# A change to a kernel

A Trainium2 kernel in raw Bass. Each change is traced through the code before it is run; then its result is given, and at the end why.

## The inputs

From the reference program:

~~~python
kernel_name = 'mk_xattn_ffn_d2_seqx_r4_72b4b3'
~~~

The reference program's inputs, by name, type and shape:

~~~text
x: float32 [8, 256, 256]
ctx_1024: float32 [8, 256, 256]
fside_Bx16xSxS2_0: float32 [8, 16, 256, 256]
mask_Bx1xSxS2_ik1: int32 [8, 1, 256, 256]
L0_xattn_W: float32 [256, 256]
L0_xattn_b: float32 [256]
L0_ffn_weight: float32 [256, 256]
L1_xattn_Wq: float32 [256, 256]
L1_xattn_Wk: float32 [256, 256]
L1_xattn_Wv: float32 [256, 256]
L1_xattn_Wo: float32 [256, 256]
L1_xattn_W1: float32 [1024, 256]
L1_xattn_b1: float32 [1024]
L1_xattn_W2: float32 [256, 1024]
L1_xattn_b2: float32 [256]
L1_xattn_g1: float32 [256]
L1_xattn_be1: float32 [256]
L1_xattn_g2: float32 [256]
L1_xattn_be2: float32 [256]
L1_ffn_Wr: float32 [256, 8]
L1_ffn_W1: float32 [8, 256, 1024]
L1_ffn_b1: float32 [8, 1024]
L1_ffn_W2: float32 [8, 1024, 256]
L1_ffn_b2: float32 [8, 256]
~~~

## The kernel

This version passes the check below. Parts that the changes do not touch are left out, as marked.

~~~python
from contextlib import ExitStack
import numpy as np
import concourse.bass as bass
from concourse import mybir
ALU = mybir.AluOpType
ACT = mybir.ActivationFunctionType
AX_X = mybir.AxisListType.X
F32 = mybir.dt.float32
F32R = mybir.dt.float32r
BF16 = mybir.dt.bfloat16
FP16 = mybir.dt.float16
I32 = mybir.dt.int32
U32 = mybir.dt.uint32
P = 128
NB, SEQ, D = 8, 256, 256
H, DK = 16, 16
QT = SEQ // P
DC = D // P
FF = 1024
FC = FF // P
NTILE = NB * QT
E = 8
CAP = max(4, -(-NB * SEQ * 2 // E))
ST = CAP // P
PAIRS = H // 2
UNITS = QT * PAIRS
# ... lines 27 to 35 left out
GROUP, SLOTS = 4, 4
A, C = "A", "C"
SEGMENTS = ("A0", "A1", "A2", "C0", "A3", "C1", "A4", "C2", "A5", "C3", "A6", "C4", "A7", "C5", "C6", "C7")
PLACE = {(name[0], int(name[1])): g for g, name in enumerate(SEGMENTS)}
ALL_UNITS = len(SEGMENTS) * UNITS
LAST_SLOT = ALL_UNITS + 3 * UNITS
def slots_of(b):
    a, c = PLACE[A, b] * UNITS, PLACE[C, b] * UNITS
    early, late = a - UNITS, c - UNITS
    at = dict(
        ln_a=early + 1 if b < 3 else early - 4, ln_a_apply=early + 2 if b < 3 else early - 3,
        k_a=early, x_biased=early + 3, q_a=early + 5, q_a_low=early + 6, mask=early + 5, va=early + 7,
        oa=a + 19, wa=(a + 20, a + 21), x1=a + 21, ln_b_apply=a + 22, hb=a + 24, had=(a + 25, a + 26),
        quant=(a + 26, a + 27), qi=a + 29, tern=a + 30, yq=a + 30, x2=a + 31,
        k=(late + 1, late + 2), k_high=late + 2, k_low=late + 3, ln_c=late, ln_c_apply=late + 1, xc=late + 3,
        q=(late + 4, late + 5), q_high=late + 5, q_low=late + 6, v=(late + 8, late + 9), v_copy=late + 9, vc=late + 10,
        xq=late + 8 if b == 0 else PLACE[C, b - 1] * UNITS + 24,
        oc=c + 21, wo=(c + 22, c + 23), y=c + 23, ln_f_apply=c + 24, z=c + 26, yb=c + 25,
        f1=tuple(c + 16 + n for n in (12, 13, 14, 15, 16, 17, 18, 19)),
        f1_copy=tuple(c + 16 + n for n in (13, 15, 17, 19)), gelu=c + 37,
        f2=tuple(c + 32 + n for n in (7, 8, 11, 12, 13, 14, 15, 16)),
        y_ffn=c + 48, ln_g=c + 49, g_scale=c + 50, x3=c + 51, ln_r=c + 53, ln_r_apply=c + 56,
# ... lines 58 to 64 stand in the diff
    if b == 4:
        at.update(f2=tuple(c + 32 + n for n in (11, 12, 12, 13, 13, 14, 15, 16)))
    if b == 6:
        at.update(k=(late + 2, late + 2), k_high=late + 2, k_low=late + 3, xc=late + 5, q=(late + 6, late + 6),
                  q_high=late + 6, q_low=late + 7, v=(late + 8, late + 8), v_copy=late + 8, vc=late + 9)
    if b > 4:
        at.update(f2=tuple(c + 32 + n for n in (7, 7, 8, 8, 9, 9, 10, 10)), y_ffn=c + 42, ln_g=c + 42, g_scale=c + 43,
                  x3=c + 44, ln_r=c + 45, ln_r_apply=c + 46, xr=c + 52, logit=c + 53, logit_copy=c + 53)
    if b > 5:
        at.update(gelu=c + 36)
    if b == 7:
        at.update(xr=c + 47, logit=c + 48, logit_copy=c + 48)
    return at
AT = [slots_of(b) for b in range(NB)]
def wait(eng, sem, value):
    if not (isinstance(value, int) and value <= 0):
        eng.wait_ge(sem, value)
def build(nc, a, out):
    with ExitStack() as ctx:
        def sb(name, shape, dt=F32):
            return ctx.enter_context(nc.sbuf_tensor(name, shape, dt))
        def psum(name, shape=(P, 512), dt=F32):
            return ctx.enter_context(nc.psum_tensor(name, list(shape), dt))
        def sem(name):
            return ctx.enter_context(nc.semaphore(name))
        normed_dram = nc.dram_tensor("normed_dram", [NB * SEQ, D], F32).ap()
        parts_dram = nc.dram_tensor("parts_dram", [2, 2, P, DC, SEQ], F32).ap()
        x_all = sb("x_all", [P, NTILE, D])
        neg_max = sb("neg_max", [P, 4, 2])
        o_inv = sb("o_inv", [P, 2, 8, 1])
        q_amax = sb("q_amax", [P, QT])
        q_scale = sb("q_scale", [P, QT])
        q_inv = sb("q_inv", [P, QT])
        logits = sb("logits", [P, NTILE, E])
        w_b_abs = sb("w_b_abs", [P, DC])
        w_b_scale = sb("w_b_scale", [P, DC])
        w_b_half = sb("w_b_half", [P, DC, 2])
        w_b_row = sb("w_b_row", [P, D])
        cols = sb("cols", [P, 2 * DC + FC])
        rows = sb("rows", [P, 4, D])
# ... lines 105 to 110 stand in the diff
        rstd = {k: sb(f"rstd_{k}", [P, QT]) for k in "ABCFGR"}
        nrm_r = sb("nrm_R", [P, QT, D])
        bits = sb("bits", [P, ROUNDS, CANDS * E], I32)
        moe_f32 = sb("moe_f32", [P, 3 * P + ST + 1 + NTILE + 1])
        comp = sb("comp", [P, ST, 5])
        idx = [sb(f"idx{i}", [P, ST], U32) for i in range(4)]
        gate1 = sb("gate_part", [P, ST])
        gate = [sb(f"gate{i}", [P, ST]) for i in range(4)]
        b1e = sb("b1e", [P, E, FC])
        layer_memory = ExitStack()
        def lay(name, shape, dt=F32):
            return layer_memory.enter_context(nc.sbuf_tensor(name, shape, dt))
        bias_t = lay("bias_t", [P, SLOTS, GROUP, SEQ])
        ctxT = {k: lay(f"ctxT_{k}", [P, DC, SEQ]) for k in (A, C)}
        v_raw = {k: lay(f"v_raw_{k}", [P, QT, D]) for k in (A, C)}
        v_rest = lay("v_rest", [P, QT, D])
        v_parts = [lay(f"v_parts_{k}", [P, QT, H, VW], BF16) for k in range(2)]
        mask_int = lay("mask_int", [P, QT, SEQ], I32)
        mask_add = lay("mask_add", [P, QT, SEQ])
        part_h, part_l = lay("part_h", [P, DC, SEQ], F32R), lay("part_l", [P, DC, SEQ], F32R)
        q_stack, k_stack = {}, {}
        q_stack[0] = lay("q_stack_0", [P, 2, 4, DC, SEQ], F32R)
        k_stack[0] = lay("k_stack_0", [P, 4, DC, SEQ], F32R)
        q_stack[1] = lay("q_stack_1", [P, 2, 4, DC, SEQ], F32R)
# ... lines 135 to 190 left out
        early = sb("early", [P, NTILE, E])
# ... lines 192 to 194 left out
        slot = sb("slot", [P, NTILE, E])
# ... lines 196 to 215 left out
        ps_o = [psum(f"ps_o{i}") for i in range(2)]
        ps_m = [psum(f"ps_m{i}") for i in range(2)]
        ld = {n: sem(f"ld_{n}") for n in ("x0", "x1", "x", "w_b", "rows", "w", "const", "ctxT_A", "ctxT_C", "v_A", "mask",
                                          "bias0", "bias1", "bias2", "bias3", "k_stack", "q_stack", "w1e", "w2e", "b2e", "moe_const")}
        scores_ready = sem("scores_ready")
        neg_ready = sem("neg_ready")
        exp_ready = sem("exp_ready")
        pt_ready = sem("pt_ready")
        hi_ready = sem("hi_ready")
        lo_ready = sem("lo_ready")
        pv_done = sem("pv_done")
        o_copied = sem("o_copied")
        o_add1 = sem("o_add1")
        o_add2 = sem("o_add2")
        o_inv_ready = sem("o_inv_ready")
        o_ready = sem("o_ready")
        ln_bn = {k: sem(f"ln_{k}_bn") for k in "ABCFGR"}
        ln_stats = {k: sem(f"ln_{k}_stats") for k in "ABCFGR"}
        ln_eps = {k: sem(f"ln_{k}_eps") for k in "ABCFGR"}
        ln_rstd = {k: sem(f"ln_{k}_rstd") for k in "ABCFGR"}
        ln_done = {k: sem(f"ln_{k}_done") for k in "ABCFGR"}
        sems = {n: sem(n) for n in (
            "part_h", "part_l", "out_h", "out_l", "q_zero_0", "q_zero_1",
            "x_biased", "qa_T", "mask_ready", "va_step", "va_ready",
            "oa_T", "oa_T_copied", "wa_out", "x1_ready",
            "hb_T", "hb_T_copied", "had_out", "q_step", "q_int_ready", "q_int_T", "q_int_T_copied",
            "tern_out", "yq_ready", "x2_ready",
            "k_out", "v_out", "v_copied", "vc_step", "vc_ready",
            "xc_T", "xc_T_copied", "q_out", "xq_kept",
            "oc_T", "oc_T_copied", "wo_out", "y_ready", "yb_ready",
            "z_T", "z_T_copied", "f1_out", "f1_copied", "gelu_done", "f2_out", "yf_ready",
            "g_scaled", "g_added", "x3_ready", "xr_T", "xr_T_copied", "logit_out", "logit_ready",
            "stored_x", "stored_n", "const_done", "wb_step", "wb_T", "wb_copied",
            "q_capped", "rt_step", "rt_exp", "rank_step", "rank_count", "sel_out", "slot_out", "slots_ready",
            "onehot_ready", "comp_out", "comp_copied", "idx_ready", "gate_step", "gate_ready",
            "gathered", "xg_T", "xT_c0", "xT_ready", "w1_out", "w1_used", "act_done", "hid_ready", "w2_out", "y_added",
            "w1_hi", "w1_lo", "w2_hi", "w2_lo", "xT_hi",
            "y_gated", "scattered", "flag_ready",
        )}
        S = sems
        def wait_apart(eng, *counts):
            counts = [(x, v if isinstance(v, int) else eng.to_reg(v)) for x, v in counts]
            eng.wait_ge(ld["const"], 16 * N_CONST)
            for x, v in counts:
                wait(eng, x, v)
        def pe_transposes(bank, src, idn, last_sem):
            for c in range(DC):
# ... lines 263 to 283 left out
        def norm_c(b):
            return nrm["A"] if b == NB - 1 else nrm["C"]
# ... lines 286 to 289 left out
        def segment(U):
            g, u = divmod(U, UNITS)
            return SEGMENTS[g][0], int(SEGMENTS[g][1]), g, u
        def pe_scores(pe, U):
            kind, b, g, u = segment(U)
            qt = u // PAIRS
            if u == 0:
                pe.wait_ge(ld["k_stack"], (g + 1) * (16 * K_LOADS))
                pe.wait_ge(ld["q_stack"], (g + 1) * (16 * Q_LOADS))
            wait(pe, neg_ready, U - 1)
            for i, h in enumerate(unit_heads(u)):
                c, j = divmod(h // 2, 4)
                ins = nc.tensor.matmul(ps_s[U % 2][:, i * SEQ:(i + 1) * SEQ],
                                       q_stack[g % 2][:, h % 2, j, c, qt * P:(qt + 1) * P],
                                       k_stack[g % 2][:, j, c, :], start=True, stop=True)
            ins.then_inc(scores_ready, 1)
        def pe_prob_transposes(pe, U):
            pe.wait_ge(exp_ready, U + 1)
            wait(pe, lo_ready, U - 1)
            for i in range(2):
                for kb in range(QT):
                    ins = nc.tensor.matmul(ps_t[U % 2][:, (i * QT + kb) * P:(i * QT + kb + 1) * P],
                                           probs[:, U % 2, i, kb * P:(kb + 1) * P], ident[:, :],
                                           start=True, stop=True, is_transpose=True)
            ins.then_inc(pt_ready, 1)
        def pe_values(pe, U):
# ... lines 316 to 319 left out
            if u == 0:
                pe.wait_ge(S["va_ready"] if kind == A else S["vc_ready"], b + 1)
# ... lines 322 to 334 left out
        def pe_prepare_a(pe, t, b):
            if t == AT[b]["q_a"]:
                pe.wait_ge(ln_done["A"], b + 1)
                if b == 1:
                    pe.wait_ge(S["wb_copied"], 2)
                if b > 0:
                    pe.wait_ge(S["part_l"], part_number(A, b, "k"))
# ... lines 342 to 345 left out
                pe_transposes(ps_m[1], nrm["A"], ident, S["qa_T"])
        def pe_rest(pe, t, b):
            at = AT[b]
            if t == at["oa"]:
                wait(pe, o_ready, PLACE[A, b] * 4 + 4)
# ... lines 351 to 353 left out
                if b == 1:
                    pe.wait_ge(S["part_l"], part_number(C, 0, "k") + 1)
# ... lines 356 to 359 left out
                if b == 7:
                    pe.wait_ge(S["part_l"], part_number(C, 6, "k") + 1)
                pe_transposes(ps_m[0], attn, ident, S["oa_T"])
# ... lines 363 to 369 left out
            if t == at["hb"]:
                pe.wait_ge(ln_done["B"], b + 1)
                pe_transposes(ps_m[0], nrm["B"], ident, S["hb_T"])
# ... lines 373 to 379 left out
            if t == at["qi"]:
                pe.wait_ge(S["q_int_ready"], b + 1)
                for c in range(DC):
                    for n in range(QT):
                        ins = nc.tensor.matmul(ps_m0_bf16(c * QT + n), q_int[:, n, c * P:(c + 1) * P],
                                               ident_b[:, :], start=True, stop=True, is_transpose=True)
# ... lines 386 to 390 left out
        def pe_prepare_c(pe, t, b):
            at = AT[b]
            for n in range(2):
                if t == at["k"][n]:
# ... lines 395 to 402 left out
                    ins = pe_features(ps_m[0], ctxT[C], w_k, n)
                    if n == 1:
                        ins.then_inc(S["k_out"], 1)
            if t == at["xc"]:
                pe.wait_ge(ln_done["C"], b + 1)
                if b < 2:
                    pe.wait_ge(S["part_l"], part_number(A, b + 2, "q") + 1)
# ... lines 410 to 413 left out
                pe_transposes(ps_m[1], norm_c(b), ident, S["xc_T"])
# ... lines 415 to 421 left out
            for n in range(2):
                if t == at["v"][n]:
                    if n == 0:
                        pe.wait_ge(S["part_l"], part_number(C, b, "q") + 1)
                    ins = pe_tokens(ps_m[1], ctxT[C], w_v, n)
                    if n == 1:
                        ins.then_inc(S["v_out"], 1)
        def pe_finish(pe, t, b):
            at = AT[b]
            if t == at["oc"]:
                wait(pe, o_ready, PLACE[C, b] * 4 + 4)
                if b == 5:
                    pe.wait_ge(S["part_l"], part_number(C, 7, "k") + 1)
                if b < 5:
                    pe.wait_ge(S["part_l"], part_number(C, b + 1, "k") + 1)
                if b > 5:
                    pe.wait_ge(S["f1_copied"], 4 * b - 1)
                pe_transposes(ps_m[0], attn, ident, S["oc_T"])
# ... lines 440 to 446 left out
            if t == at["z"]:
                pe.wait_ge(ln_done["F"], b + 1)
                pe_transposes(ps_m[0], nrm["F"], ident, S["z_T"])
# ... lines 450 to 470 left out
            for n in range(FC):
                if t == at["f2"][n]:
                    if n == 0:
                        pe.wait_ge(S["gelu_done"], b + 1)
                        if b < 4:
                            pe.wait_ge(S["part_l"], part_number(A, b + 4, "q") + 1)
# ... lines 477 to 486 left out
            if t == at["xr"]:
# ... lines 488 to 494 left out
                pe_transposes(ps_m[1], nrm["R"], ident, S["xr_T"])
# ... lines 496 to 504 left out
        def pe_layers(pe):
            for t in range(-UNITS, LAST_SLOT):
# ... lines 507 to 516 left out
                for b in range(NB):
# ... lines 518 to 529 left out
        nrm_used = {"A": S["qa_T"], "B": S["hb_T"], "C": S["xc_T"], "F": S["z_T"], "G": S["x3_ready"], "R": S["xr_T"]}
        def ve_ln_apply(ve, k, b, src, dst=None):
# ... lines 532 to 534 left out
            for t in range(QT):
                ins = nc.vector.tensor_scalar(dst[:, t, :], src(t), mv[k][:, t, 0:1], rstd[k][:, t:t + 1],
                                              ALU.subtract, ALU.mult)
            ins.then_inc(ln_done[k], 1)
        def xtile(b):
            return lambda t: x_all[:, 2 * b + t, :]
        def xpair(b):
            return x_all[:, 2 * b:2 * b + 2, :]
        def tokens(bank):
            return bank[:, :].rearrange("p (t d) -> p t d", t=QT)
        def ve_neg_scores(ve, U):
            kind, b, g, u = segment(U)
            qt = u // PAIRS
            slot, round_ = u // 2 % SLOTS, u // 2 // SLOTS
            if u == 0 and kind == A:
                ve.wait_ge(S["mask_ready"], b + 1)
            if u % 2 == 0 and kind == C:
                ve.wait_ge(ld[f"bias{slot}"], b * 32 + 16 * (round_ + 1))
            wait(ve, exp_ready, U - 3)
            ve.wait_ge(scores_ready, U + 1)
            for i, h in enumerate(unit_heads(u)):
                add = mask_of(b)[:, qt, :] if kind == A else bias_t[:, slot, h % GROUP, :]
                ins = nc.vector.tensor_tensor_reduce(neg[:, U % 4, i, :], ps_s[U % 2][:, i * SEQ:(i + 1) * SEQ], add,
                                                     -1.0, 3.0e38, ALU.add, ALU.min, neg_max[:, U % 4, i:i + 1])
            ins.then_inc(neg_ready, 1)
        def ve_low_part(ve, U):
            wait(ve, pv_done, U - 3)
            ve.wait_ge(hi_ready, U + 1)
            nc.vector.tensor_tensor(p_lo[:, U % 4, :], ps_t[U % 2][:, :], p_hi[:, U % 4, :],
                                    ALU.subtract).then_inc(lo_ready, 1)
        def ve_part_low(ve, n, src, scale):
            wait(ve, S["out_l"], n * 16)
            ve.wait_ge(S["part_h"], n + 1)
            nc.vector.scalar_tensor_tensor(flat(part_l), src, scale, flat(part_h).bitcast(F32),
                                           ALU.mult, ALU.subtract).then_inc(S["part_l"], 1)
        def ve_prepare_a(ve, t, b):
            at = AT[b]
# ... lines 572 to 577 stand in the diff
                ve_part_low(ve, part_number(A, b, "q"), ps_m[1][:, :], DK ** -0.5)
        def ve_rest(ve, t, b):
            at = AT[b]
            if t == at["x1"]:
                ve.wait_ge(S["x_biased"], b + 1)
                ve.wait_ge(S["wa_out"], b + 1)
                nc.vector.tensor_tensor(xpair(b), tokens(ps_m[0]), xpair(b), ALU.add).then_inc(S["x1_ready"], 1)
                ve.wait_ge(S["x1_ready"], b + 1)
                ve_ln_stats(ve, "B", b, xtile(b))
            if t == at["ln_b_apply"]:
                ve_ln_apply(ve, "B", b, xtile(b))
            if t == at["quant"][0]:
                step = b * 4
                ve.wait_ge(S["had_out"], b + 1)
                nc.vector.tensor_reduce(q_amax[:, :], tokens(ps_m[0]), AX_X,
                                        ALU.max, apply_absolute_value=True).then_inc(S["q_step"], 1)
                ve.wait_ge(S["q_step"], step + 1)
                nc.vector.tensor_scalar(q_scale[:, :], q_amax[:, :], 1e-5, 1.0 / 7.0,
                                        ALU.max, ALU.mult).then_inc(S["q_step"], 1)
                ve.wait_ge(S["q_step"], step + 2)
                nc.vector.reciprocal(q_inv[:, :], q_scale[:, :]).then_inc(S["q_step"], 1)
# ... lines 599 to 618 left out
        def ve_prepare_c(ve, t, b):
# ... lines 620 to 623 left out
            if t == at["ln_c_apply"]:
                if b == NB - 1:
                    ve.wait_ge(S["qa_T"], NB)
# ... lines 627 to 669 left out
        def ve_layers(ve):
            for t in range(-UNITS, LAST_SLOT):
# ... lines 672 to 682 left out
                for b in range(NB):
# ... lines 684 to 686 left out
                for b in range(NB):
# ... lines 688 to 695 left out
        def ac_high_part(ac, U):
            wait(ac, pv_done, U - 3)
            ac.wait_ge(pt_ready, U + 1)
            nc.scalar.activation(p_hi[:, U % 4, :], ps_t[U % 2][:, :], ACT.Copy).then_inc(hi_ready, 1)
        def ac_part_high(ac, n, src, scale):
            wait(ac, S["part_l"], n)
            wait(ac, S["out_h"], n * 16)
            nc.scalar.activation(flat(part_h), src, ACT.Copy, scale=scale).then_inc(S["part_h"], 1)
        def ac_prepare_a(ac, t, b):
            at = AT[b]
            if t == at["k_a"]:
                ac.wait_ge(ld["ctxT_A"], b * 16 + 16)
                ac_part_high(ac, part_number(A, b, "k"), flat(ctxT[A]), 1.0)
            if t == at["q_a"]:
                ac.wait_ge(S["qa_T"], b + 1)
                ac_part_high(ac, part_number(A, b, "q"), ps_m[1][:, :], DK ** -0.5)
# ... lines 712 to 771 left out
        def ac_layers(ac):
            for t in range(-UNITS, LAST_SLOT):
# ... lines 774 to 782 left out
                for b in range(NB):
# ... lines 784 to 790 left out
            po.wait_ge(ln_eps[k], b + 1)
            nc.gpsimd.tensor_tensor(rstd[k][:, :], var_eps[k][:, :], half_neg[:, :], ALU.pow).then_inc(ln_rstd[k], 1)
        def po_split_values(po, k, b, n, step_sem, ready_sem):
            raw = v_raw[k][:, :, :].rearrange("p t (h d) -> p t h d", h=H)
            rest = v_rest[:, :, :].rearrange("p t (h d) -> p t h d", h=H)
            part = [v_parts[PLACE[k, b] % 2][:, :, :, i * DK:(i + 1) * DK] for i in range(3)]
            if n > 0:
                po.wait_ge(step_sem, 4 * b + n)
            for t in range(QT):
                if n == 0:
                    ins = nc.gpsimd.tensor_copy(part[0][:, t], raw[:, t])
                if n == 1:
                    ins = nc.gpsimd.tensor_tensor(rest[:, t], raw[:, t], part[0][:, t], ALU.subtract)
                if n == 2:
                    ins = nc.gpsimd.tensor_copy(part[1][:, t], rest[:, t])
                if n == 3:
                    ins = nc.gpsimd.tensor_tensor(raw[:, t], rest[:, t], part[1][:, t], ALU.subtract)
                if n == 4:
                    ins = nc.gpsimd.tensor_copy(part[2][:, t], raw[:, t])
            ins.then_inc(step_sem if n < 4 else ready_sem, 1)
        def po_prepare_a(po, t, b):
# ... lines 812 to 818 stand in the diff
                nc.gpsimd.tensor_tensor(part_l[:, :, :], ctxT[A][:, :, :], part_h[:, :, :].bitcast(F32),
                                        ALU.subtract).then_inc(S["part_l"], 1)
            if t == at["x_biased"]:
                po.wait_ge(ld["rows"], 16 * 4)
                po.wait_ge(ln_done["A"], b + 1)
                nc.gpsimd.tensor_tensor(xpair(b), xpair(b), rows[:, 0:1, :].to_broadcast([P, QT, D]),
                                        ALU.add).then_inc(S["x_biased"], 1)
            if t == at["mask"]:
                po.wait_ge(ld["mask"], b * 16 + 16)
                wait(po, neg_ready, 0 if b < 2 else PLACE[A, 0 if b == 2 else b - 1] * UNITS + UNITS)
                nc.gpsimd.tensor_scalar(mask_of(b)[:, :, :], mask_int[:, :, :], 0, MASKED,
                                        ALU.is_equal, ALU.mult).then_inc(S["mask_ready"], 1)
            for n in range(5):
                if t == at["va"] + n:
                    if n == 0:
                        po.wait_ge(ld["v_A"], b * 16 + 16)
                        wait(po, pv_done, max(PLACE[A, b] - 1, 0) * UNITS)
                    po_split_values(po, A, b, n, S["va_step"], S["va_ready"])
        def po_rest(po, t, b):
            at = AT[b]
            if t == at["x1"]:
# ... lines 840 to 843 left out
        def po_prepare_c(po, t, b):
# ... lines 845 to 851 left out
            for n in range(5):
                if t == at["vc"] + n:
                    if n == 0:
                        po.wait_ge(S["v_copied"], b + 1)
                        po.wait_ge(pv_done, (PLACE[C, b] - 1) * UNITS)
# ... lines 857 to 879 left out
        def po_o_normalise(po, half):
# ... lines 881 to 883 left out
            nc.gpsimd.tensor_tensor(o_sum[:, i, :, :], o_raw[:, i, :, 0:DK], o_raw[:, i, :, DK:2 * DK],
                                    ALU.add).then_inc(o_add1, 1)
            po.wait_ge(o_add1, half + 1)
            nc.gpsimd.tensor_tensor(o_sum[:, i, :, :], o_sum[:, i, :, :], o_raw[:, i, :, 2 * DK:3 * DK],
                                    ALU.add).then_inc(o_add2, 1)
            po.wait_ge(o_add2, half + 1)
            po.wait_ge(o_inv_ready, half + 1)
            if j == 0 and g > 0:
                before = SEGMENTS[g - 1]
                po.wait_ge(S["oa_T"] if before[0] == A else S["oc_T"], int(before[1]) + 1)
            dst = attn[:, qt, i * P:(i + 1) * P].rearrange("p (h d) -> p h d", h=8)
            nc.gpsimd.tensor_tensor(dst, o_sum[:, i, :, :], o_inv[:, i, :, :].to_broadcast([P, 8, DK]),
                                    ALU.mult).then_inc(o_ready, 1)
        def po_layers(po):
            for t in range(-UNITS, LAST_SLOT):
                if half_at(t) is not None:
                    po_o_normalise(po, half_at(t))
                if t == 0:
                    po_zero_stack(po)
                for b in range(NB):
                    po_prepare_a(po, t, b)
# ... lines 905 to 914 stand in the diff
                ins.then_inc(S["wb_step"], 1)
# ... lines 916 to 921 stand in the diff
                step(nc.vector.tensor_scalar(w_b_half[:, :, 0], w_b_scale[:, :], 0.5, None, ALU.mult))
                step(nc.vector.tensor_scalar(w_b_half[:, :, 1], w_b_scale[:, :], -0.5, None, ALU.mult))
            if s == 1:
                for c in range(DC):
                    step(nc.vector.tensor_scalar(w_b_pos[:, c, :], w_b[:, c, :], w_b_half[:, c, 0:1], None, ALU.is_gt))
                    step(nc.vector.tensor_scalar(w_b_negv[:, c, :], w_b[:, c, :], w_b_half[:, c, 1:2], None, ALU.is_lt))
            if s == 2:
                for c in range(DC):
                    step(nc.vector.tensor_copy(w_b_bc[:, c, :], w_b_scale[:, c:c + 1].to_broadcast([P, P])))
                step(nc.vector.tensor_tensor(w_b_tern[:, :, :], w_b_pos[:, :, :], w_b_negv[:, :, :], ALU.subtract))
        N_START = 11
        def pe_start(pe, s):
            if s != 3:
                return
            pe.wait_ge(S["wb_step"], N_START)
            wait(pe, S["part_l"], 2)
            pe_transposes(ps_m[0], w_b_tern, ident, S["wb_T"])
            for c in range(DC):
                ins = nc.tensor.matmul(ps_m[1][:, c * P:(c + 1) * P], w_b_bc[:, c, :], ident[:, :],
                                       start=True, stop=True)
            ins.then_inc(S["wb_T"], 1)
        def ac_start(ac, s):
            if s != 3:
                return
            ac.wait_ge(S["wb_T"], 2)
# ... lines 947 to 952 stand in the diff
                    ins = nc.gpsimd.memset(v_parts[k][:, t, :, 3 * DK:VW], 1.0)
            ins.then_inc(S["const_done"], 1)
            po.wait_ge(S["const_done"], 2)
        def po_zero_stack(po):
            nc.gpsimd.memset(q_stack[1][:, :, :, :, :].bitcast(F32), 0.0).then_inc(S["q_zero_1"], 1)
        ps_h = [ps_s[0], ps_s[1], ps_t[0]]
        ps_c = ps_t[1]
        def tok(ap):
            return ap[:, :, :].rearrange("p t e -> p (t e)")
        def every_tile(ap):
            return ap[:, :, :].to_broadcast([P, NTILE, E])
        def every_expert(ap):
            return ap[:, :, :].to_broadcast([P, NTILE, E])
        N_ROUTE = 5 + 6
        def ve_route(ve):
            done = [0]
            def step(ins):
                ins.then_inc(S["rt_step"], 1)
                done[0] += 1
                ve.wait_ge(S["rt_step"], done[0])
            ve.wait_ge(ld["moe_const"], 16 * N_MOE_CONST)
            ve.wait_ge(S["logit_ready"], NB)
            step(nc.vector.tensor_reduce(rt_max[:, :, :], logits[:, :, :], AX_X, ALU.max))
            step(nc.vector.tensor_tensor(rt_shift[:, :, :], logits[:, :, :], every_expert(rt_max), ALU.subtract))
# ... lines 977 to 988 left out
            step(nc.vector.tensor_tensor(score_r1[:, :, :], score[:, :, :], info[:, :, :, 2], ALU.subtract))
            step(nc.vector.tensor_copy(info[:, :, :, 3], score_r1[:, :, :]))
            step(nc.vector.tensor_tensor(score_r2[:, :, :], score_r1[:, :, :], info[:, :, :, 3], ALU.subtract))
# ... lines 992 to 1039 left out
        def ve_slots(ve):
# ... lines 1041 to 1052 left out
            step(nc.vector.tensor_tensor(early[:, :, :], ps_m[1][:, 0:P].rearrange("p (t e) -> p t e", e=E),
                                         every_tile(room), ALU.is_lt))
            step(nc.vector.tensor_tensor(tied[:, :, :], early[:, :, :], equal[:, :, :], ALU.mult))
# ... lines 1056 to 1059 left out
            step(nc.vector.tensor_scalar(slot[:, :, :], slot_1[:, :, :], -1.0, None, ALU.add))
            firsts = moe_f32[:, 3 * P:3 * P + ST + 1].rearrange("p (o s) -> p o s", o=1)
            step(nc.vector.tensor_tensor(slot_ge[:, :, :, :].rearrange("p t e s -> p (t e) s"),
                                         slot[:, :, :].rearrange("p t (e o) -> p (t e) o", o=1)
                                         .to_broadcast([P, NTILE * E, ST + 1]),
                                         firsts.to_broadcast([P, NTILE * E, ST + 1]), ALU.is_ge))
            nc.vector.tensor_tensor(in_block[:, :, :, :].rearrange("p t e s -> p (t e) s"),
                                    slot_ge[:, :, :, 0:ST].rearrange("p t e s -> p (t e) s"),
                                    slot_ge[:, :, :, 1:].rearrange("p t e s -> p (t e) s"), ALU.subtract)
            step(nc.vector.tensor_reduce(tok(block_no), slot_ge[:, :, :, 1:ST].rearrange("p t e s -> p (t e) s"),
                                         AX_X, ALU.add))
            nc.vector.scalar_tensor_tensor(tok(place), tok(block_no), -float(P), tok(slot), ALU.mult, ALU.add
# ... lines 1072 to 1100 left out
        def ve_split_tokens(ve, e):
            ve.wait_ge(S["xT_hi"], e + 1)
            for c in range(DC):
                ins = nc.vector.tensor_tensor(xT_l[:, c, :], ps_m[c][:, :], xT_h[:, c, :].bitcast(F32), ALU.subtract)
# ... lines 1105 to 1112 left out
        def ve_expert(ve, e):
            for hc in range(FC):
# ... lines 1115 to 1117 left out
                nc.vector.tensor_tensor(hid_l[:, hc, :], hid_e[:, hc % 4, :], hid_h[:, hc, :].bitcast(F32),
                                        ALU.subtract).then_inc(S["hid_ready"], 1)
# ... lines 1120 to 1133 left out
        def ve_low_w1(ve, e):
            for n in range(4):
                half = slice((n % 2) * 512, (n % 2 + 1) * 512)
                ve.wait_ge(S["w1_hi"], 4 * e + n + 1)
                ins = nc.vector.tensor_tensor(w1_l[:, n // 2, half], w1e[:, n // 2, half],
                                              w1_h[:, n // 2, half].bitcast(F32), ALU.subtract)
# ... lines 1140 to 1148 left out
        def pe_gathered(pe, e):
            pe.wait_ge(S["gathered"], (e + 1) * 16 * ST)
            wait(pe, S["xT_ready"], e)
            for c in range(DC):
                for st in range(ST):
                    ins = nc.tensor.matmul(ps_m[c][:, st * P:(st + 1) * P], xg[:, st, c * P:(c + 1) * P], ident[:, :],
# ... lines 1155 to 1202 left out
        def ac_expert(ac, e):
# ... lines 1204 to 1221 left out
            for i in range(2):
                ac.wait_ge(S["y_added"], 2 * e + i + 1)
                for st in (2 * i, 2 * i + 1):
                    ins = nc.scalar.activation(y_g[:, st, :], y_e[:, st, :], ACT.Copy, scale=gate[e % 4][:, st:st + 1])
# ... lines 1226 to 1234 left out
        def po_low_w1(po, e):
            for n in range(4):
                half = slice((n % 2) * 512, (n % 2 + 1) * 512)
                po.wait_ge(S["w1_hi"], 4 * e + n + 1)
                ins = nc.gpsimd.tensor_tensor(w1_l[:, n // 2, half], w1e[:, n // 2, half],
                                              w1_h[:, n // 2, half].bitcast(F32), ALU.subtract)
            ins.then_inc(S["w1_lo"], 1)
        def po_low_w2(po, e):
            for n in range(4):
                po.wait_ge(S["w2_hi"], 4 * e + n + 1)
                nc.gpsimd.tensor_tensor(w2_l[:, 2 * n:2 * n + 2, :], w2e[:, 2 * n:2 * n + 2, :],
                                        w2_h[:, 2 * n:2 * n + 2, :].bitcast(F32), ALU.subtract).then_inc(S["w2_lo"], 1)
# ... lines 1247 to 1265 left out
        def _(sp):
            def load_a(b):
                if b > 0:
                    sp.wait_ge(S["part_l"], part_number(A, b - 1, "k") + 1)
                sp.dma_start(ctxT[A][:, :, :], a["ctxT"][b]).then_inc(ld["ctxT_A"], 16)
            def load_mask(b):
                wait(sp, S["mask_ready"], b)
                sp.dma_start(mask_int[:, :, :], a["mask"][b]).then_inc(ld["mask"], 16)
            def load_va(b):
                wait(sp, S["va_ready"], b)
                sp.dma_start(v_raw[A][:, :, :], a["ctx"][b]).then_inc(ld["v_A"], 16)
            def load_c(b):
                wait(sp, S["v_out"], b)
                sp.dma_start(ctxT[C][:, :, :], a["ctxT"][b]).then_inc(ld["ctxT_C"], 16)
            def load_bias(b, group):
                slot, round_ = group % SLOTS, group // SLOTS
                if round_ == 1:
                    sp.wait_ge(neg_ready, PLACE[C, b] * UNITS + 2 * slot + 2)
                elif b > 0:
                    sp.wait_ge(neg_ready, PLACE[C, b - 1] * UNITS + UNITS // 2 + 2 * slot + 2)
                qt, quad = divmod(group, H // GROUP)
                sp.dma_start(bias_t[:, slot, :, :], a["bias"][b][:, qt, quad * GROUP:(quad + 1) * GROUP]
                             ).then_inc(ld[f"bias{slot}"], 16)
            def parts_out(kind, b, which):
                n, g = part_number(kind, b, which), PLACE[kind, b]
                if which == "k":
                    wait(sp, ld["k_stack"], g * (16 * K_LOADS))
                else:
                    wait(sp, ld["q_stack"], g * (16 * Q_LOADS))
                sp.wait_ge(S["part_h"], n + 1)
                sp.dma_start(parts_dram["kq".index(which), 0], part_h[:, :, :].bitcast(F32)).then_inc(S["out_h"], 16)
                sp.wait_ge(S["part_l"], n + 1)
                sp.dma_start(parts_dram["kq".index(which), 1], part_l[:, :, :].bitcast(F32)).then_inc(S["out_l"], 16)
            def stack_free(kind, b):
# ... lines 1300 to 1302 left out
                wait(sp, scores_ready, max(g - 1, 0) * UNITS)
            def k_in(kind, b):
                n, buffer = part_number(kind, b, "k"), PLACE[kind, b] % 2
                stack_free(kind, b)
                for i in range(4):
                    if i % 2 == 0:
                        sp.wait_ge(S["out_h" if i == 0 else "out_l"], n * 16 + 16)
                    sp.dma_start(k_stack[buffer][2 * DK * i:2 * DK * (i + 1), :, :, :].bitcast(F32),
                                 parts_dram[0, i // 2].rearrange("(j r) c q -> r j c q", j=4)).then_inc(ld["k_stack"], 16)
            def q_in(kind, b):
                n, buffer = part_number(kind, b, "q"), PLACE[kind, b] % 2
                sp.wait_ge(S[f"q_zero_{buffer}"], 1)
                stack_free(kind, b)
                for i in (0, 2, 1, 3):
                    if i < 2:
                        sp.wait_ge(S["out_h" if i == 0 else "out_l"], n * 16 + 16)
                    for par in range(2):
                        first = 2 * DK * i + DK * par
                        sp.dma_start(q_stack[buffer][first:first + DK, par, :, :, :].bitcast(F32),
                                     parts_dram[1, i % 2].rearrange("(j r) c q -> r j c q", j=4)[DK * par:DK * (par + 1)]
                                     ).then_inc(ld["q_stack"], 16)
            def store_x(f):
                sp.wait_ge(S["x3_ready"], f + 1)
                sp.dma_start(out.rearrange("(b t p) d -> b p t d", p=P, t=QT)[f], xpair(f)).then_inc(S["stored_x"], 16)
            def store_normed(f):
                sp.wait_ge(ln_done["R"], f + 1)
# ... lines 1329 to 1345 stand in the diff
                if t == at["k_low"] + 1:
                    parts_out(C, b, "k")
                    k_in(C, b)
                if t == at["q_low"] + 1:
                    parts_out(C, b, "q")
                    q_in(C, b)
                if t == at["v"][1] + 1 and b + 1 < NB:
                    load_c(b + 1)
            def biases(t, b):
                first = PLACE[C, b] * UNITS
                for slot in range(SLOTS):
                    if b > 0 and t == PLACE[C, b - 1] * UNITS + UNITS // 2 + 2 * slot:
                        load_bias(b, slot)
                    if t == first + 2 * slot:
                        load_bias(b, SLOTS + slot)
            def stores(t, b):
                at = AT[b]
                if t == at["x3"] + 1:
                    store_x(b)
                if t == at["ln_r_apply"] + 1:
                    store_normed(b)
            def slot(t):
                for b in range(NB):
                    prepare_c(t, b)
                    prepare_a(t, b)
                    biases(t, b)
                    stores(t, b)
            sp.dma_start(x_all[:, 0:QT, :], a["x"][0]).then_inc(ld["x0"], 16)
# ... lines 1374 to 1387 stand in the diff
            for t in range(0, UNITS):
                slot(t)
                if t == 8:
                    sp.dma_start(x_all[:, 2 * QT:NTILE, :].rearrange("p (b t) d -> p b t d", t=QT),
                                 a["x"][2:NB].rearrange("b p t d -> p b t d")).then_inc(ld["x"], 16)
                    for dst, src in ((w_o, "w_o"), (w_1, "w_1"), (w_2, "w_2"), (w_r, "w_r")):
                        sp.dma_start(dst[:, :, :], a[src]).then_inc(ld["w"], 16)
                    for group in range(SLOTS):
                        load_bias(0, group)
                    for dst, src, n in ((moe_f32, "moe_f32", 2), (bits, "bits", 3), (b1e, "b1e", 3)):
                        sp.dma_start(dst[:, :] if n == 2 else dst[:, :, :], a[src]).then_inc(ld["moe_const"], 16)
            for t in range(UNITS, LAST_SLOT):
                slot(t)
            sp.wait_ge(S["logit_ready"], NB)
            sp.dma_start(w1e[:, :, :], a["w1e"][0]).then_inc(ld["w1e"], 16)
            sp.dma_start(w2e[:, :, :], a["w2e"][0]).then_inc(ld["w2e"], 16)
            for e in range(E):
                sp.dma_start(b2e[:, e, :], a["b2e"][e:e + 1, :].to_broadcast([P, D])).then_inc(ld["b2e"], 16)
            def next_weights(e):
                sp.wait_ge(S["w1_lo"], e + 1)
                sp.dma_start(w1e[:, :, :], a["w1e"][e + 1]).then_inc(ld["w1e"], 16)
                sp.wait_ge(S["w2_lo"], 4 * e + 4)
                sp.dma_start(w2e[:, :, :], a["w2e"][e + 1]).then_inc(ld["w2e"], 16)
            for e in range(E - 1):
                next_weights(e)
            sp.wait_ge(S["stored_x"], 16 * NB)
            sp.wait_ge(S["stored_n"], 16 * NB)
            sp.wait_ge(S["scattered"], 16 * ST * E)
        @block.tensor
        def _(pe):
            pe.wait_ge(ld["const"], 16 * N_CONST)
            pe_layers(pe)
            pe_threshold(pe)
            pe_slots(pe)
            def first():
                pe_compact(pe, 0)
                pe_compact(pe, 1)
                pe_gathered(pe, 0)
            first()
            for e in range(E):
# ... lines 1428 to 1434 stand in the diff
            ve_slots(ve)
            ve.wait_ge(ld["b2e"], 16 * E)
            ve_first(ve)
            for e in range(E):
# ... lines 1439 to 1444 stand in the diff
            ac_first(ac)
            for e in range(E):
# ... lines 1447 to 1453 stand in the diff
            po.wait_ge(S["stored_n"], 16 * NB)
            po_first(po)
            for e in range(E):
                po_expert(po, e)
N_CONST, N_WEIGHTS, N_MOE_CONST = 2, 9, 3
K_LOADS, Q_LOADS = 4, 8
def kernel(**inputs):
    import concourse.bacc as bacc
    from concourse.bass_utils import run_bass_kernel_spmd
    i = {k: np.asarray(v) for k, v in inputs.items()}
    part = np.arange(P)
    arrays = {
        "x": i["x"],
        "ctx": i["ctx_1024"],
        "ctxT": i["ctx_1024"].transpose(0, 2, 1),
        "bias": i["fside_Bx16xSxS2_0"],
        "mask": i["mask_Bx1xSxS2_ik1"][:, 0],
        "w_a": i["L0_xattn_W"].T,
        "had": hadamard(D),
        "w_b": i["L0_ffn_weight"],
        "w_q": i["L1_xattn_Wq"].T, "w_k": i["L1_xattn_Wk"].T, "w_v": i["L1_xattn_Wv"].T, "w_o": i["L1_xattn_Wo"].T,
# ... lines 1475 to 1481 left out
        "ident": np.eye(P, dtype=np.float32),
# ... lines 1483 to 1491 left out
    out = nc.dram_tensor("out", [NB * SEQ, D], F32, kind="ExternalOutput").ap()
# ... lines 1493 to 1495 left out
    a["mask"] = a["mask"].rearrange(tokens, p=P)
    a["ctxT"] = a["ctxT"].rearrange("b (c p) s -> b p c s", p=P)
# ... lines 1498 to 1504 left out
    return r.results[0]["out"].reshape(NB, SEQ, D)
# ... lines 1506 to 1510 left out
~~~

## The check

Each version is built for the chip and then run in the instruction-level simulator with its race detector on. The run must end, and the outputs must be finite and agree with the reference within bounds. A version can fail by a data race, a semaphore race, a deadlock, NaN or inf, wrong values, a read of memory that it has not written, or a refusal by the build. The simulator fills memory that was never written with NaN and refuses most reads of bytes that still belong to an earlier tile. The race detector takes semaphore waits and drains, with what follows from them, as order. Queue order serves between TensorE's matmuls and transposes, except in the row-tile case below; on another engine it does not order a compute instruction's write after an earlier compute instruction's read, whatever the distance. It also counts as data races, when nothing orders them, two engines on one PSUM bank and 32-partition quadrant, reads included; two matmuls from different row tiles of one tiling mode into one bank and quadrant; and two Pool instructions in which different Q7 cores both read or both write the same 16 partitions, the cores being counted from each operand's start partition. A wait on an engine's compute instruction covers its earlier compute instructions. Most reads of SBUF or PSUM bytes last written under another tensor's name are refused, padding included.

## Change 1, to the kernel above

~~~diff
--- before.py
+++ after.py
@@ -58,7 +58,7 @@
         xr=c + 58, logit=c + 59, logit_copy=c + 59,
     )
     if b == 0:
-        at.update(ln_a=early, ln_a_apply=early + 1)
+        at.update(ln_a=early, ln_a_apply=early + 1, x_biased=early + 15, mask=early + 3, va=early + 4)
     if b in (1, 7):
         at.update(oa=a + 20, wa=(a + 21, a + 22), x1=a + 22, ln_b_apply=a + 23, hb=a + 25, had=(a + 26, a + 27),
                   quant=(a + 27, a + 28), qi=a + 30, tern=a + 31, yq=a + 31, x2=a + 32)
@@ -105,6 +105,7 @@
         ident = sb("ident", [P, P])
         ident_b = sb("ident_b", [P, P], BF16)
         half_neg = sb("half_neg", [P, QT])
+        warm = sb("warm", [P, 2])
         st6 = {k: sb(f"st6_{k}", [P, QT, 6]) for k in "ABCFGR"}
         mv = {k: sb(f"mv_{k}", [P, QT, 2]) for k in "ABCFGR"}
         var_eps = {k: sb(f"var_eps_{k}", [P, QT]) for k in "ABCFGR"}
@@ -572,6 +573,10 @@
             if t == at["ln_a"]:
                 ve.wait_ge(ld[f"x{b}" if b < 2 else "x"], 16)
                 ve_ln_stats(ve, "A", b, xtile(b))
+            if t == at["k_a"] and b == 0:
+                ve.wait_ge(S["part_h"], 1)
+                nc.vector.tensor_tensor(part_l[:, :, :], ctxT[A][:, :, :], part_h[:, :, :].bitcast(F32),
+                                        ALU.subtract).then_inc(S["part_l"], 1)
             if t == at["ln_a_apply"]:
                 ve_ln_apply(ve, "A", b, xtile(b))
             if t == at["q_a_low"]:
@@ -812,7 +817,7 @@
             at = AT[b]
             if t == at["ln_a"]:
                 po_rstd(po, "A", b)
-            if t == at["k_a"]:
+            if t == at["k_a"] and b > 0:
                 n = part_number(A, b, "k")
                 wait(po, S["out_l"], n * 16)
                 po.wait_ge(S["part_h"], n + 1)
@@ -905,10 +910,6 @@
                     po_rest(po, t, b)
                     po_prepare_c(po, t, b)
                     po_finish(po, t, b)
-        def ve_constants(ve):
-            nc.vector.memset(q_stack[0][:, :, :, :, :].bitcast(F32), 0.0).then_inc(S["q_zero_0"], 1)
-            ve.wait_ge(ld["const"], 16 * N_CONST)
-            nc.vector.tensor_copy(ident_b[:, :], ident[:, :])
         def ve_start(ve, s):
             done = [(0, 4, 8)[s] if s < 3 else None]
             def step(ins):
@@ -916,6 +917,8 @@
                 done[0] += 1
                 ve.wait_ge(S["wb_step"], done[0])
             if s == 0:
+                ve.wait_ge(ld["const"], 16 * N_CONST)
+                nc.vector.tensor_copy(ident_b[:, :], ident[:, :])
                 ve.wait_ge(ld["w_b"], 16)
                 step(nc.vector.tensor_reduce(w_b_abs[:, :], w_b[:, :, :], AX_X, ALU.add, apply_absolute_value=True))
                 step(nc.vector.tensor_scalar(w_b_scale[:, :], w_b_abs[:, :], 1.0 / D, 1e-5, ALU.mult, ALU.max))
@@ -947,6 +950,7 @@
             nc.scalar.copy(w_b_ternT[:, :, :].rearrange("p c q -> p (c q)"), ps_m[0][:, :]).then_inc(S["wb_copied"], 1)
             nc.scalar.copy(w_b_row[:, :], ps_m[1][:, 0:D]).then_inc(S["wb_copied"], 1)
         def po_start(po):
+            nc.gpsimd.memset(q_stack[0][:, :, :, :, :].bitcast(F32), 0.0).then_inc(S["q_zero_0"], 1)
             nc.gpsimd.memset(half_neg[:, :], -0.5).then_inc(S["const_done"], 1)
             for k in range(2):
                 for t in range(QT):
@@ -1329,17 +1333,17 @@
                 sp.dma_start(normed_dram.rearrange("(b t p) d -> b p t d", p=P, t=QT)[f], nrm["R"][:, :, :]).then_inc(S["stored_n"], 16)
             def prepare_a(t, b):
                 at = AT[b]
-                if t == at["k_a"] + 1:
+                if b > 0 and t == at["k_a"] + 1:
                     parts_out(A, b, "k")
                     k_in(A, b)
                     if b + 1 < NB:
                         load_a(b + 1)
-                if t == at["q_a"] + 2:
+                if b > 0 and t == at["q_a"] + 2:
                     parts_out(A, b, "q")
                     q_in(A, b)
-                if t == at["mask"] + 2 and b + 1 < NB:
+                if t == max(at["mask"] + 2, 0) and b + 1 < NB:
                     load_mask(b + 1)
-                if t == at["va"] + 5 and b + 1 < NB:
+                if t == max(at["va"] + 5, 0) and b + 1 < NB:
                     load_va(b + 1)
             def prepare_c(t, b):
                 at = AT[b]
@@ -1374,14 +1378,17 @@
             load_a(0)
             for dst, src in ((cols, "cols"), (ident, "ident")):
                 sp.dma_start(dst[:, :], a[src]).then_inc(ld["const"], 16)
+            parts_out(A, 0, "k")
             load_mask(0)
             load_va(0)
+            k_in(A, 0)
+            parts_out(A, 0, "q")
+            load_a(1)
             sp.dma_start(w_b[:, :, :], a["w_b"]).then_inc(ld["w_b"], 16)
+            q_in(A, 0)
+            sp.dma_start(x_all[:, QT:2 * QT, :], a["x"][1]).then_inc(ld["x1"], 16)
             for n in range(4):
                 sp.dma_start(rows[:, n, :], a["rows"][n:n + 1, :].to_broadcast([P, D])).then_inc(ld["rows"], 16)
-            sp.dma_start(x_all[:, QT:2 * QT, :], a["x"][1]).then_inc(ld["x1"], 16)
-            for t in range(-UNITS, 0):
-                slot(t)
             for dst, src in ((w_a, "w_a"), (had, "had"), (w_k, "w_k"), (w_v, "w_v"), (w_q, "w_q")):
                 sp.dma_start(dst[:, :, :], a[src]).then_inc(ld["w"], 16)
             load_c(0)
@@ -1428,7 +1435,6 @@
                 pe_expert(pe, e)
         @block.vector
         def _(ve):
-            ve_constants(ve)
             ve_layers(ve)
             ve_route(ve)
             ve_threshold(ve)
@@ -1439,6 +1445,7 @@
                 ve_expert(ve, e)
         @block.scalar
         def _(ac):
+            nc.scalar.activation(warm[:, 1:2], warm[:, 0:1], ACT.Copy)
             ac.wait_ge(ld["const"], 16 * N_CONST)
             ac_layers(ac)
             ac_route(ac)
@@ -1447,7 +1454,6 @@
                 ac_expert(ac, e)
         @block.gpsimd
         def _(po):
-            po.wait_ge(ld["const"], 16 * N_CONST)
             po_start(po)
             po_layers(po)
             po.wait_ge(S["stored_x"], 16 * NB)
~~~

### Trace

1. The hunks in order.
 - `slots_of`, b == 0: `x_biased=early + 15, mask=early + 3, va=early + 4`. This moves Pool slots for `x_all`, `mask_of(0)` and `v_parts`.
 - New SBUF tensor `warm`, [P, 2] F32.
 - `ve_prepare_a`: a subtraction on Vector for b == 0, reading `ctxT[A]` and `part_h`, writing `part_l`, incrementing `part_l`.
 - `po_prepare_a`: the Pool subtraction is now only for b > 0.
 - `ve_constants` is removed. The `ident_b` copy and its `ld["const"]` wait go to `ve_start`, s == 0.
 - `po_start`: gains the memset of `q_stack[0]` with `q_zero_0`.
 - SP `prepare_a`: k and q parts only for b > 0; mask and va reloads at `max(..., 0)`.
 - SP preamble: `parts_out`, `k_in`, `q_in` for (A, 0) and `load_a(1)` are written in line; x[1] is issued later; the slots from -16 to -1 are dropped.
 - Vector block: `ve_constants(ve)` is gone. Scalar block: `nc.scalar.activation(warm[:, 1:2], warm[:, 0:1], ACT.Copy)` comes first. Pool block: the `ld["const"]` wait is gone.

2. Slots for b = 0. `PLACE[A, 0]` is 0, UNITS is 2 * 8 = 16, so a = 0 and early = -16. Then `k_a` = -16, `ln_a` = -16, `ln_a_apply` = -15, `q_a` = -11, `q_a_low` = -10, mask = -13, va = -12 to -8, and x_biased = -1. All lie within `range(-UNITS, LAST_SLOT)`, so each is emitted once. The in-place bias add waits `ln_done["A"]` for b + 1 = 1, so the normalisation reads of `x_all` tiles 0 and 1 are finished. `x1` at slot 21 waits `x_biased` 1. The moved add stays ordered.

3. The subtraction moved to Vector. The write of `part_l` for number 0 follows `ve.wait_ge(S["part_h"], 1)`. That count comes from `ac_part_high`, whose caller `ac_prepare_a` had waited for `ld["ctxT_A"]` 16 first, so the wait covers `ctxT[A]` too. Both inputs are SBUF and start at partition 0, in one quadrant. The next write, number 1, is `ve_part_low` with `wait(ve, S["out_l"], 16)` and a `part_h` wait of 2. `out_l` reaches 16 once `parts_out(A, 0, "k")` has stored `part_l`. Pool's first write is now for b = 1 and waits `out_l` at its own part number times 16. The increments of `part_l` remain one per part. Closed on ordering.

4. SP preamble, could it wait for ever? x0, `ctxT[A]`, cols and ident are issued before the first wait. `parts_out(A, 0, "k")` waits `part_h` 1 and `part_l` 1. Scalar gets past `ld["const"]` 32 and `ctxT_A` 16 from DMAs already issued; Vector follows. `k_in` waits `out_h` 16 and `out_l` 16, both issued. `load_a(1)` waits `part_number(A, 0, "k") + 1` = 1, met. `q_in` needs `q_zero_0` 1, which Pool gives at its start without a wait.

5. `w_b` is issued after `parts_out(A, 0, "q")`, which needs the Vector subtraction of slot -10. `ve_start(s = 0)` waits `ld["w_b"]`. Does it run before slot -10? If so, Vector and SP would block each other. The call site is in the left-out lines of `ve_layers`, so this cannot be decided. `pe_start` waits `wb_step` 11 and `part_l` 2, which is compatible with either placement.

6. Rows are issued after `q_in(A, 0)`. Pool needs them at slot -1, and nothing SP waits for before that comes from Pool later than `q_zero_0`. Mask at -13 needs `load_mask(0)`, issued after the first parts. va at -12 needs `load_va(0)`, issued next to it. Neither makes SP wait on Pool in return.

7. The loop from slot 0. `mask + 2` = -11 and `va + 5` = -7 both become 0 by the `max`, so `load_mask(1)` and `load_va(1)` are still issued once, waiting for `mask_ready` 1 and `va_ready` 1. For b = 1, early = 0: `k_a + 1` = 1, `q_a + 2` = 7, mask 7, va 12, all unchanged. For b = 7 nothing negative appears and `b + 1 < NB` stops the reloads. No load is lost.

8. Removed waits. Pool's `ld["const"]` wait stood before memsets that write only `half_neg`, `v_parts` and now `q_stack[0]`; none of them reads cols or ident. `ident_b` is still written by Vector, after the const wait and earlier on that queue than the `q_int` work whose semaphore PE awaits before the bf16 transposes. The new memset of `q_stack[0]` is ordered with the later DMA writes by `sp.wait_ge(S["q_zero_0"], 1)`.

9. The new Scalar instruction. `sb("warm", [P, 2])` only reserves the tensor. Who writes `warm[:, 0:1]`? The added lines contain two mentions: the allocation and the activation. The name is new with this diff, so no unchanged line can write under it. The activation writes `warm[:, 1:2]`, the other column, and reads column 0. No memset and no DMA targets it, and it stands first in the Scalar block with no wait before it. ScalarE computes `func(scale * in + bias)`, according to the Trainium skill (ScalarE: Activation LUTs), so the Copy takes its input from SBUF as a real operand. Nothing uses the output, yet the read of 128 unwritten values takes place on every schedule. Bytes another tensor left there would be refused as well.

10. Shape and legality of that line are fine: fp32, one element per partition, SBUF to SBUF, disjoint columns. Since no other instruction touches `warm`, no race arises.

11. Weighing. The open question of step 5 is only possible and depends on unseen lines. The read in step 9 is certain, and it is the very first Scalar instruction, ahead of any wait. The check counts such a read of unwritten memory by an activation as a failure in itself; NaN in `warm[:, 1:2]` would be its result rather than an earlier event. The forecast is a refused read of never-written memory at the warm-up activation.

Verdict before the run: it reads memory that it has not written, or goes out of bounds (chance of passing: 6 in 100).

### Result

The version read memory that it had not written, or went out of bounds.

~~~text
RuntimeError: Attempt to read data for sbuf tensor warm (id: 22) accessed memory that's uninitialized
~~~

## Trying a fix

Step 9 found this fault: the message's never-written tensor `warm` is the input `warm[:, 0:1]` of the first Scalar activation. The repair must write that column and order the read after it; a Vector memset with its own semaphore does so without shifting any existing count.

~~~diff
--- before.py
+++ after.py
@@ -252,5 +252,5 @@
             "gathered", "xg_T", "xT_c0", "xT_ready", "w1_out", "w1_used", "act_done", "hid_ready", "w2_out", "y_added",
             "w1_hi", "w1_lo", "w2_hi", "w2_lo", "xT_hi",
-            "y_gated", "scattered", "flag_ready",
+            "y_gated", "scattered", "flag_ready", "warm_ready",
         )}
         S = sems
@@ -1436,4 +1436,5 @@
         @block.vector
         def _(ve):
+            nc.vector.memset(warm[:, 0:1], 0.0).then_inc(S["warm_ready"], 1)
             ve_layers(ve)
             ve_route(ve)
@@ -1446,4 +1447,5 @@
         @block.scalar
         def _(ac):
+            ac.wait_ge(S["warm_ready"], 1)
             nc.scalar.activation(warm[:, 1:2], warm[:, 0:1], ACT.Copy)
             ac.wait_ge(ld["const"], 16 * N_CONST)
~~~

The memset stands first on Vector with no wait, so Scalar's new wait for 1 must be met, and column 0 is written before it is read. One more semaphore keeps the printed total, about 155, below the 256 on the core, of which some are reserved. The remaining risk is the open question of step 5: if `ve_start` likely ran before slot -10, its `w_b` wait would deadlock with SP. The wait of `pe_start` for `part_l` 2 suggests a later placement. Chance of passing: 86 in 100.

The patched version passed the check.

The run confirms that `warm[:, 0:1]` is now written and its read ordered, and, in the simulator, that the waits of step 5 end; the patched version was not run on a chip. The patch cures the fault and keeps the whole change. It gives up the start without a wait on Scalar: the warm-up activation now waits for one Vector instruction. Where `ve_start` is called rests on left-out lines, as the forecast said.

## Why change 1 failed

The rule that decides is the check's own: a version can fail by a read of memory that it has not written, and for this activation's input it does so whether or not the result is used. Before the change the Scalar block began with the `ld["const"]` wait and had no warm-up read.

For a chip, the printed code shows no consumer of `warm[:, 1:2]`: the activation would copy leftover bytes into a column that no printed line uses. The memset of the fix therefore meets the check's rule, but changes no value that another printed line uses.

The trace in hindsight. The forecast of the trace was right, and step 9 decided it. Its count of 128 values holds, one per partition. Step 3's numbers hold too: the next `part_l` write waits `out_l` 16 and `part_h` 2. Step 6's "nothing SP waits for before that comes from Pool later than `q_zero_0`" holds for what SP waits for directly. SP's wait for `part_l` 2 does rest indirectly on Pool's `rstd` of slot -16, but that stands on Pool's queue ahead of the mask and the rows, so the step's conclusion stands. Step 5 rested on left-out lines of `ve_layers`; the patched version keeps the printed order of the `w_b` load, so its doubt of a deadlock is settled for the simulator.

To carry over. When a change adds an instruction that reads a newly allocated tensor, a warm-up included, look for the write of its input bytes and for the wait or drain that orders that write before the read, even if the output is never used.
